# A change to a kernel

A Trainium2 kernel in raw Bass. Each change is traced through the code before it is run; then its result is given, and at the end why.

## The inputs

The reference program's inputs, by name, type and shape:

~~~text
x: float32 [4, 1024, 256]
cond_1024: float32 [4, 256]
ctx_1024: float32 [4, 77, 256]
mask_BxS2_bf1: bool [4, 77]
mask_SxS_bk0: bool [1024, 1024]
L0_xcond_adaLN_W: float32 [256, 2304]
L0_xcond_adaLN_b: float32 [2304]
L0_xcond_norm1_w: float32 [256]
L0_xcond_qkv_W: float32 [256, 768]
L0_xcond_attn_out_W: float32 [256, 256]
L0_xcond_normc_w: float32 [256]
L0_xcond_cq_W: float32 [256, 256]
L0_xcond_ck_W: float32 [256, 256]
L0_xcond_cv_W: float32 [256, 256]
L0_xcond_co_W: float32 [256, 256]
L0_xcond_norm2_w: float32 [256]
L0_xcond_mlp_W1: float32 [256, 1024]
L0_xcond_mlp_b1: float32 [1024]
L0_xcond_mlp_W2: float32 [1024, 256]
L0_xcond_mlp_b2: float32 [256]
L1_xcond_ln_gamma: float32 [256]
L1_xcond_ln_beta: float32 [256]
L1_xcond_Wq: float32 [256, 256]
L1_xcond_Wk: float32 [256, 256]
L1_xcond_Wv: float32 [256, 256]
L1_xcond_router_W: float32 [768, 3]
L1_xcond_router_b: float32 [3]
L1_xcond_e_w1: float32 [3, 768, 512]
L1_xcond_e_b1: float32 [3, 512]
L1_xcond_e_w2: float32 [3, 512, 256]
L1_xcond_e_b2: float32 [3, 256]
L1_xcond_gate_w1: float32 [768, 256]
L1_xcond_gate_b1: float32 [256]
L1_xcond_gate_w2: float32 [256, 256]
L1_xcond_gate_b2: float32 [256]
L1_xcond_out_w: float32 [256, 256]
L1_xcond_out_b: float32 [256]
L2_xcond_W_mod: float32 [256, 1536]
L2_xcond_b_mod: float32 [1536]
L2_xcond_W_qkv: float32 [256, 768]
L2_xcond_b_qkv: float32 [768]
L2_xcond_W_proj: float32 [256, 256]
L2_xcond_b_proj: float32 [256]
L2_xcond_W_qc: float32 [256, 256]
L2_xcond_b_qc: float32 [256]
L2_xcond_W_kvc: float32 [256, 512]
L2_xcond_b_kvc: float32 [512]
L2_xcond_W_cproj: float32 [256, 256]
L2_xcond_b_cproj: float32 [256]
L2_xcond_W_mlp1: float32 [256, 1024]
L2_xcond_b_mlp1: float32 [1024]
L2_xcond_W_mlp2: float32 [1024, 256]
L2_xcond_b_mlp2: float32 [256]
L3_xcond_Wq: float32 [256, 256]
L3_xcond_bq: float32 [256]
L3_xcond_Wkv: float32 [256, 512]
L3_xcond_bkv: float32 [512]
L3_xcond_Wp: float32 [256, 256]
L3_xcond_bp: float32 [256]
L3_xcond_Wss_q: float32 [256, 512]
L3_xcond_bss_q: float32 [512]
L3_xcond_Wss_kv: float32 [256, 512]
L3_xcond_bss_kv: float32 [512]
~~~

## The kernel

This version passes the check below. Parts that the changes do not touch are left out, as marked.

~~~python
from contextlib import ExitStack
import numpy as np
import concourse.bass as bass
from concourse import mybir
F32 = mybir.dt.float32
BF16 = mybir.dt.bfloat16
FP8 = mybir.dt.float8e4
U8 = mybir.dt.uint8
ALU = mybir.AluOpType
ACT = mybir.ActivationFunctionType
AX = mybir.AxisListType
P = 128
NB, SEQ, D = 4, 1024, 256
NT = SEQ // P
KT = D // P
H, HD = 16, 16
HG = 4
NG = H // HG
HALF = 512
NH = SEQ // HALF
NC = 77
CTX = NB * NC
MLP = 4 * D
MT_ = MLP // P
E3, RH = 3, 512
# ... lines 26 to 29 left out
LIVE = 2
LIVE0 = (NT - LIVE) * P
LIVE_N = LIVE * P
MASKED = -float(2 ** 100)
MAX_ROW = (16, 0)
BIAS_ROW = (17, 1)
MOD0, MOD2, MODQ, MODK = 0, 9 * D, 15 * D, 17 * D
MODN = 19 * D
# ... lines 38 to 48 stand in the diff
        ctx.enter_context(nc.allow_non_contiguous_dma(reason="vectors by feature, a few hundred elements each"))
        def sb(name, shape, dt=F32):
            return ctx.enter_context(nc.sbuf_tensor(name, shape, dt))
        def sem(name):
            return ctx.enter_context(nc.semaphore(name))
        X = sb("x_tok", [P, NB * NT, D])
        BIG = sb("big", [P, 16384])
        PR = sb("probs", [P, 8448])
        W = sb("weights", [P, 4096])
        W12 = sb("weights_mlp", [P, 4096])
        XN = sb("xn_tok", [P, NT, D])
        XT = sb("x_T", [P, KT, SEQ])
        OT = sb("o_T", [P, SEQ])
        OTC = sb("o_T_cross", [P, HALF])
        KV = sb("k_v_cross", [P, 1264])
        GB = sb("gates_biases", [P, 7 * D])
        ident = sb("ident", [P, P])
        bigI = sb("ident_masked", [P, P], BF16)
        onesb = sb("ones_b", [P, P], BF16)
        COLS = sb("group_cols", [P, NCOLS])
        EB = sb("group_bias", [P, 6, KT, 2])
        QS = sb("q_scale", [P, 2])
        MODC = sb("mod_cols", [P, MODN // P, NB])
        AB = sb("ln_affine", [P, 8, KT, 2, NB])
        LNW = sb("ln_weights", [P, 5, KT])
        QB = sb("q_bias", [P, 6, KT])
        B1 = sb("mlp_b1", [P, 2, MT_])
        NHLF = sb("eps_tile", [P, 3, NT])
        ST = sb("bn_stats", [P, 3, NT, 6])
        MV = sb("mean_var", [P, 3, NT, 2])
        RS = sb("rstd", [P, 3, NT])
        FEWT = sb("few", [1, 8])
        MHALF = sb("minus_half", [P, NT])
        NMP = sb("max_halves", [P, 2, HG, NT, NH])
        NM = sb("row_max", [P, 4, 160])
        NMC = sb("row_max_cross", [P, NH, KT, 160])
        REC = sb("recip", [P, 2, 4, HG])
        RECC = sb("recip_cross", [P, 2, 4, HG])
        condT = sb("cond_T", [P, KT, NB])
        csT = sb("silu_cond_T", [P, KT, NB])
        AKV = sb("l3_kv_scale", [P, KT, NB])
        CST = sb("ctx_stats", [NC, NB, 6])
        CMV = sb("ctx_mean_var", [NC, NB, 2])
        CRS = sb("ctx_rstd", [NC, 2, NB])
        PS = ctx.enter_context(nc.psum_tensor("ps", [P, 8, HALF], F32))
        QE = BIG[:, 0:4096].rearrange("p (g n) -> p g n", g=NG)
        KE = BIG[:, 4096:8192].rearrange("p (g n) -> p g n", g=NG)
# ... lines 96 to 101 left out
        MQ = PR[:, 4096:6144].bitcast(FP8).rearrange("p (t n) -> p t n", t=NT)
        VS = PR[:, 6144:8448]
# ... lines 104 to 116 left out
        KBF = [KE[:, e, HALF:HALF + LIVE_N] for e in range(2)]
        xnf = XN[:, :, :].rearrange("p a b -> p (a b)")
        MWB = BIG[:, 0:KT * MODN].rearrange("p (k m) -> p k m", k=KT)
        MBIAS = BIG[0:NB, 9728:9728 + MODN]
        MROW = MBIAS
        KCW = PR[:, 0:3072].rearrange("p (l k m) -> p l k m", l=3, k=KT)
        BV3 = PR[:, 3072:3328]
        CTK = W12[0:NC, 0:3072].rearrange("p (v b m) -> p v b m", v=3, b=NB)
        condR = W12[0:NB, 3072:3072 + D]
        CXT = xnf[:, 0:3 * KT * CTX].rearrange("p (v k n) -> p v k n", v=3, k=KT)
        xtf = XT[:, :, :].rearrange("p a b -> p (a b)")
        W1K = xtf[:, 0:512].rearrange("p (k m) -> p k m", k=KT)
# ... lines 129 to 138 stand in the diff
        MRU = GB[0:NB, 1256:1276].bitcast(U8)[:, 0:NC]
        MRF, MRB = GB[0:NB, 1280:1280 + NC], GB[0:NB, 1360:1360 + NC]
        BVC = GB[:, 1536:1792]
        FSUM, FLEFT, FBOTH = OT[0:1, 0:LIVE_N], OT[0:1, LIVE_N:2 * LIVE_N], OT[0:1, 2 * LIVE_N:3 * LIVE_N]
        F_DEAD, F_MIXED, F_LIVE, F_DIFF, F_SUM = (FEWT[0:1, i:i + 1] for i in range(5))
        FEW = FEWT[0:1, 5:6].bitcast(mybir.dt.int32)
# ... lines 145 to 151 left out
        HE = [BIG[:, c:c + 2048].rearrange("p (r n) -> p r n", r=RT) for c in (12288, 14336)]
        GT = [PR[:, c:c + 1024].rearrange("p (r n) -> p r n", r=KT) for c in (0, 1024)]
# ... lines 154 to 176 left out
        KCd = nc.dram_tensor("kc_groups", [3, P, NG, NB, NC], F32, kind="Internal").ap()
        VCd = nc.dram_tensor("vc_rows", [3, NB, NC, 288], F32, kind="Internal").ap()
        MODd = nc.dram_tensor("mod_rows", [NB, MODN], F32, kind="Internal").ap()
        A1d = nc.dram_tensor("l1_scores_w", [P, 1256], F32, kind="Internal").ap()
        named = {}
        def sems(prefix, names):
            for n in names.split():
# ... lines 184 to 192 stand in the diff
        ln_st, ln_mv, ln_ep, ln_rs, ln_norm = sems("l1_ln_", "stats mean_var eps rstd rows")
        (e_mx, e_mxs, e_rl, e_sr, e_pxn, e_r2, e_r3, e_rex, e_r4, e_r5, e_rp, e_hps, e_hsb, e_b0, e_b1, e_b2, e_ops, e_ho, e_tg, e_fd) = sems(
            "e_", "max max_scaled logits recip probs_n r_max r_shift r_exp r_den r_recip r_probs hidden_ps hidden base0 base1 base2 out_ps mixed tanh added")
        w_late, b2_in, cross_w, bv_in, e_yg = sems("", "expert_w_late expert_b2_in cross_w_in bias_v_in e_gated")
        L1_LOADS = E3 * 3 + 9
        y_out = sem("y_out")
        mod_chunks = [(a, min(a + HALF, z)) for lo, z in ((MOD0, MOD2), (MOD2, MODQ), (MODQ, MODK), (MODK, MODN)) for a in range(lo, z, HALF)]
        def at(names, name):
            return names.index(name) + 1
        def colview(ap):
            return ap.rearrange("(c p) -> p c", p=P)
        def rowsview(ap):
            return ap.rearrange("(k p) m -> p k m", p=P)
        def bcast(ap, n=P):
            return ap.rearrange("(a m) -> a m", a=1).broadcast_to([n, ap.shape[0]])
        block = ctx.enter_context(nc.Block())
        L = ["L0_xcond_", "L1_xcond_", "L2_xcond_", "L3_xcond_"]
        L0, L1, L2, L3 = L
        def tiles17(ap):
            return ap.rearrange("p (t n) -> p t n", n=288)[:, :, 0:272].rearrange("p t (h c) -> p t h c", c=17)[:, :, :, HD:HD + 1]
# ... lines 213 to 301 left out
            def at(self, slot):
                q, i = divmod(slot, self.per)
                return self.block(q) + (i,)
# ... lines 305 to 600 left out
        M = Layer1()
# ... lines 602 to 604 left out
        @block.sync
        def _(sp):
# ... lines 607 to 663 stand in the diff
            sp.wait_ge(dve_prep, len(DVE_PREP))
            def region_sp(R):
                pre = L[R.l]
                def gate(b, chunk, dst, done):
                    base = {0: MOD0, 2: MOD2}[R.l]
                    sp.dma_start(dst, MODd[b:b + 1, base + chunk * D:base + (chunk + 1) * D].broadcast_to([P, D])).then_inc(done, 16)
                sp.dma_start(W1, rowsview(io[pre + ("mlp_W1" if R.l == 0 else "W_mlp1")])).then_inc(R.w1_in, 16)
                if R.l == 2:
                    sp.dma_start(BX, bcast(io[L2 + "b_cproj"])).then_inc(R.w1_in, 16)
                    sp.dma_start(B3, bcast(io[L3 + "bp"])).then_inc(R.w1_in, 16)
# ... lines 674 to 751 left out
            sp.dma_start(Wcq, rowsview(io[L2 + "W_qc"])).then_inc(cross_w, 16)
            sp.dma_start(Wco, rowsview(io[L2 + "W_cproj"])).then_inc(cross_w, 16)
            sp.dma_start(Wcq3, rowsview(io[L3 + "Wq"])).then_inc(cross_w, 16)
            sp.dma_start(Wco3, rowsview(io[L3 + "Wp"])).then_inc(cross_w, 16)
# ... lines 756 to 758 left out
        def _(pe):
            def mm(out, lhsT, rhs, first=True, last=True):
                return pe.matmul(out, lhsT, rhs, start=first, stop=last)
            pe.wait_ge(cond_in, 16)
            pe.wait_ge(const_in, 2 * 16)
# ... lines 764 to 801 stand in the diff
                for m in range(KT):
                    for kt in range(KT):
                        last = mm(PS[:, 1 + i * KT + m, 0:CTX], w[:, kt, m * P:(m + 1) * P], CXT[:, 0, kt, :], kt == 0, kt == 1)
            last.then_inc(pe_prep, 1)
            for m in range(KT):
                for kt in range(KT):
                    last = pe.transpose(PS[:, 5, (m * KT + kt) * P:(m * KT + kt + 1) * P], W1Q[:, kt, m * P:(m + 1) * P], ident[:, :])
            last.then_inc(pe_prep, 1)
            pe.wait_ge(dve_prep, at(DVE_PREP, "wq_T"))
            for m in range(KT):
                for kt in range(KT):
# ... lines 813 to 825 stand in the diff
                    n = R.number[key]
                    if n >= 7:
# ... lines 828 to 1196 left out
        def _(dve):
            def step(ins, name):
                ins.then_inc(dve_prep, 1)
                assert done.append(name) is None and DVE_PREP[len(done) - 1] == name, name
            def wait(name):
                dve.wait_ge(dve_prep, at(DVE_PREP, name))
            done = []
            dve.memset(CRS[:, :, :], 0.0)
            dve.memset(NM[:, :, :], 0.0)
            dve.memset(NMC[:, :, :, :], 0.0)
            dve.memset(onesb[:, :], 1.0)
# ... lines 1208 to 1233 stand in the diff
                    dve.wait_ge(pe_prep, at(PE_PREP, "mod_a" if i == 0 else "mod_b"))
# ... lines 1235 to 1246 stand in the diff
                for kt in range(KT):
                    A, B = AB[:, n, kt, 0, :], AB[:, n, kt, 1, :]
                    if n < 3:
                        dve.tensor_scalar(A, MODC[:, scale // P + kt, :], 1.0, LNW[:, n, kt:kt + 1], ALU.add, ALU.mult)
# ... lines 1251 to 1256 left out
                    if n == 3:
                        last = dve.tensor_scalar(B, MODC[:, 0, :], 0.0, LNW[:, 4, kt:kt + 1], ALU.mult, ALU.add)
                    elif n == 5:
                        last = dve.memset(B, 0.0)
# ... lines 1261 to 1339 stand in the diff
            dve.wait_ge(v_zero, 1)
            assert len(done) == len(DVE_PREP)
            few_dve = dve.value_load(FEW)
            def msk(e):
# ... lines 1344 to 1348 left out
            def region_dve(R):
                def normalize(src_bank, out, m, e, qh, rec, own, own_at, last):
                    src = PS[:, src_bank, :].rearrange("p (t j m) -> p t j m", t=4, j=HG)
                    dve.reciprocal(rec, src[:, :, :, HD]).then_inc(own, 1)
                    dve.wait_ge(own, own_at)
                    dst = out[:, 4 * qh:4 * qh + 4, m * P:(m + 1) * P].rearrange("p t (j x d) -> p t j x d", j=HG, x=2)[:, :, :, e, :]
# ... lines 1355 to 1371 left out
                def slot(tok):
# ... lines 1373 to 1380 left out
                    for n in nms:
# ... lines 1382 to 1385 left out
                        dve.scalar_tensor_tensor(q, PS[:, R.bank(key), :], maxrow(g % 2), q, ALU.mult, ALU.add).then_inc(R.frees(key), 1)
# ... lines 1387 to 1390 left out
                def pair_stats(key, n, b, i):
                    dve.wait_ge(*R.freed(key))
                    for t in (2 * i, 2 * i + 1):
                        last = dve.bn_stats(ST[:, R.stats(n, b, 0)[0], t, :], X[:, b * NT + t, :])
                    return last
                def add_rows(key, b, i):
                    x = X[:, b * NT + 2 * i:b * NT + 2 * i + 2, :].rearrange("p a d -> p (a d)")
# ... lines 1398 to 1404 stand in the diff
                    kind = tok[0]
                    if kind == "slot":
                        slot(tok)
                    elif kind == "lnA":
# ... lines 1409 to 1414 stand in the diff
                            last = pair_stats(("m2", b, hf, 1) if i == 3 else ("oP", i - 1, b, 2 * hf + 1), i, b, 2 * hf + 1)
                        last.then_inc(R.ln_st, 1)
# ... lines 1417 to 1420 left out
                    elif kind == "lnB":
# ... lines 1422 to 1424 left out
                        for t in range(4 * hf, 4 * hf + 4):
                            dve.tensor_scalar(XN[:, t, :], X[:, b * NT + t, :], MV[:, par, t, 0:1], RS[:, par, t:t + 1], ALU.subtract, ALU.mult).then_inc(R.ln_norm, 1)
# ... lines 1427 to 1500 left out
                    elif kind == "cm":
                        _, x, b, g, hf = tok
                        for j in range(HG):
                            key, c = tok + (j,), 32 * j + 16 * (1 - g % 2)
                            dve.wait_ge(*R.full(key))
                            if R.l == 2:
                                src = PS[:, R.bank(key), 0:4 * NC].rearrange("p (t a n) -> p t a n", t=2, a=2)
                                dst = NMC[:, hf, g // 2, 32 * j:32 * j + 32].rearrange("p (a c) -> p c a", a=2)[:, 2 * (g % 2):2 * (g % 2) + 2, :]
                            else:
                                src = PS[:, R.bank(key), 0:4 * NC].rearrange("p (t n) -> p t n", t=4)
                                dst = NMC[:, hf, g // 2, c:c + 4]
# ... lines 1512 to 1529 left out
                        if R.l == 2 and qr:
                            pair_stats(("m2", b, hf, 0), 3, b, 2 * hf)
# ... lines 1532 to 1539 stand in the diff
            with dve.Else():
                region_dve(GENR)
            def layer1_dve():
                for tok in M.order:
                    kind = tok[0]
                    if kind == "pro":
# ... lines 1546 to 1548 left out
                        dve.tensor_tensor(ANC, ps, ANB.rearrange("p (m a) -> p m a", a=1).broadcast_to([P, 14, NB]), ALU.add).then_inc(M.frees(tok + (0,)), 1)
# ... lines 1550 to 1659 left out
        def _(act):
# ... lines 1661 to 1749 left out
            def layer1_act():
                for tok in M.order:
# ... lines 1752 to 1779 left out
                    elif kind in ("G", "E"):
# ... lines 1781 to 1783 left out
                        for r in range(KT if kind == "G" else RT):
                            q = 14 * h + r + (0 if kind == "G" else 2 + 4 * tok[3])
                            dst = GT[hf][:, r, :] if kind == "G" else HE[(3 * h + tok[3]) % 2][:, r, :]
# ... lines 1787 to 1794 left out
                    elif kind == "F2":
# ... lines 1796 to 1798 left out
                        act.activation(TG[:, k % 2, :], TG[:, k % 2, :], ACT.Tanh, scale=0.5).then_inc(e_tg, 1)
# ... lines 1800 to 1802 left out
        def _(pool):
            pool.wait_ge(const_in, 2 * 16)
            pool.tensor_scalar(bigI[:, :], ident[:, :], MASKED, 0.0, ALU.mult, ALU.add)
# ... lines 1806 to 1813 stand in the diff
                dst = Wrot[:, kt, :].rearrange("p (h a d) -> p h a d", a=2, d=HD // 2)
# ... lines 1815 to 1830 stand in the diff
                def add_bias(i, b, hf, bias):
                    pool.wait_ge(R.ln_norm, 4 * R.lns[i, b, hf] + 4)
                    x = X[:, b * NT + 4 * hf:b * NT + 4 * hf + 4, :]
                    pool.tensor_tensor(x, x, rows(bias, 4), ALU.add).then_inc(R.biased, 1)
                def gate_out(b):
                    pool.wait_ge(R.o_in, (3 if R.l == 2 else 2) * 16 * (b + 1))
                    pool.tensor_tensor(Wo, Wo, rows(GA, KT), ALU.mult).then_inc(R.o_g, 1)
                    if R.l == 2:
                        pool.tensor_tensor(BA, BA, GA, ALU.mult).then_inc(R.ba_g, 1)
# ... lines 1840 to 1916 left out
    io = {n: nc.dram_tensor(f"in_{n}", a.shape, mybir.dt.from_np(a.dtype), kind="ExternalInput").ap() for n, a in arrays.items()}
# ... lines 1918 to 1921 left out
~~~

## The check

Each version is built for the chip and then run in the instruction-level simulator with its race detector on. The run must end, and the outputs must be finite and agree with the reference within bounds. A version can fail by a data race, a semaphore race, a deadlock, NaN or inf, wrong values, a read of memory that it has not written, or a refusal by the build. The simulator fills memory that was never written with NaN and refuses most reads of bytes that still belong to an earlier tile.

## Change 1, to the kernel above

~~~diff
--- before.py
+++ after.py
@@ -38,11 +38,12 @@
 LN_EPS = [1e-5, 1e-5, 1e-5, 1e-5, 1e-6, 1e-6, 1e-6, 1e-5]
 C_MSK, C_MAX, C_BIAS, C_SUM = 0, 2, 4, 6
 NCOLS = 8
-POOL_VS, POOL_WROT, POOL_EPS, POOL_CTX, POOL_VCS, POOL_VS2 = 1, 3, 5, 7, 8, 10
-PE_PREP = ["cond_T", "mask_sum", "mod_a", "mod_b", "mod_T", "ctx_T", "kc", "l1_kv", "wq_T", "l1_a", "vc_0", "vc_1", "vc_2"]
-DVE_PREP = (["zeros", "cond_T"] + [f"mask_{t}" for t in range(NT)]
-            + ["few_sums", "few_dead", "few_live", "few_left", "few_both", "few_mixed", "few_diff", "few_total", "few", "mod_a", "mod_b", "key_bias", "mod_T", "ab", "q_scale", "eb", "ctx_stats", "ctx_rows", "ctx_T",
-               "kc_live", "kc", "kc_rows", "l1_kv", "wq_T", "l1_a", "vc_0", "vc_1", "vc_2", "mask_row_f", "mask_row"])
+POOL_VS, POOL_VCS, POOL_ONES, POOL_EPS, POOL_CTX, POOL_WROT, POOL_AKV = 1, 2, 3, 5, 7, 8, 9
+PE_PREP = ["cond_T", "ctx_T", "kc", "l1_kv", "wq_T", "l1_a", "vc_0", "vc_1", "mod_a", "mod_b", "mod_T", "mask_sum", "kc_2", "vc_2"]
+DVE_PREP = (["zeros", "cond_T", "q_scale", "ctx_stats", "ctx_rows", "eb", "ctx_T", "kc_live", "kc", "kc_rows", "l1_kv", "wq_T", "l1_a", "vc_0", "vc_1", "mod_a", "mod_b"]
+            + [f"mask_{t}" for t in range(NT)]
+            + ["mod_T", "ab", "ctx_2", "few_sums", "few_dead", "few_live", "few_left", "few_both", "few_mixed", "few_diff", "few_total", "few", "key_bias",
+               "kc_2", "vc_2", "mask_row_f", "mask_row"])
 def pixart_kernel(nc, io):
     ctx = ExitStack()
     with ctx:
@@ -129,10 +130,12 @@
         W1V = xtf[:, 512:1024].rearrange("p (k m) -> p k m", k=KT)
         W1Q = xtf[:, 1024:1536].rearrange("p (k m) -> p k m", k=KT)
         W1QT = xtf[:, 1536:2048].rearrange("p (k m) -> p k m", k=KT)
-        KCF = BIG[:, 0:3 * NG * CTX].rearrange("p (l g b n) -> p l g b n", l=3, g=NG, b=NB)
-        VCS = BIG[0:NC, 5888:5888 + NB * 288].rearrange("p (b n) -> p b n", b=NB)
+        later = X[:, NT:NB * NT, :].rearrange("p a b -> p (a b)")
+        KCF = later[:, 0:3 * NG * CTX].rearrange("p (l g b n) -> p l g b n", l=3, g=NG, b=NB)
+        VCA = later[0:NC, 3696:3696 + 2 * NB * 288]
+        VCS = [VCA[:, c:c + NB * 288].rearrange("p (b n) -> p b n", b=NB) for c in (0, NB * 288)]
         K1T = OT[:, 0:KT * CTX].rearrange("p (k n) -> p k n", k=KT)
-        MKU = xnf.bitcast(U8).rearrange("p (t n) -> p t n", t=NT)
+        MKU = W12[:, 0:2048].bitcast(U8).rearrange("p (t n) -> p t n", t=NT)
         LIVB, LIVU = OTC[:, 0:CTX], OTC[:, 320:320 + NC].bitcast(U8)
         A1 = GB[:, 0:640].rearrange("p (k b n) -> p k b n", k=KT, b=NB)
         V1T = GB[:, 640:1256].rearrange("p (k b n) -> p k b n", k=KT, b=NB)
@@ -184,9 +187,9 @@
                 if prefix + n not in named:
                     named[prefix + n] = sem(prefix + n)
             return [named[prefix + n] for n in names.split()]
-        x_in, cond_in, modw_in, ctx_in, l1w_in, const_in, small_in = sems("", "x_in cond_in mod_w_in ctx_in l1_w_in const_in small_in")
+        x_in, x_rest_in, cond_in, modw_in, ctx_in, kcw_in, l1w_in, const_in, small_in = sems("", "x_in x_rest_in cond_in mod_w_in ctx_in kc_w_in l1_w_in const_in small_in")
         mask_in = sems("mask_in_", "first second")
-        maskrow_in, kc_out, vc_out, mod_out, mrow_out, a1_out, a1_in = sems("", "mask_row_in kc_out vc_out mod_out mask_row_out a1_out a1_in")
+        maskrow_in, kc_out, vc0_out, vc_out, mod_out, mrow_out, a1_out, a1_in = sems("", "mask_row_in kc_out vc_out_first vc_out mod_out mask_row_out a1_out a1_in")
         pe_prep, dve_prep, pool_prep, act_prep, pool_go = sems("", "pe_prep dve_prep pool_prep act_prep ctx_mean_var")
         w_in = [sem(f"w_in{l}") for l in range(3)]
         cs_in, v_zero = sems("", "cos_sin_in v_zeroed")
@@ -607,57 +610,65 @@
             sp.dma_start(condR, io["cond_1024"]).then_inc(cond_in, 16)
             sp.dma_start(ident[:, :], io["ident"]).then_inc(const_in, 16)
             sp.dma_start(COLS[:, :], io["group_cols"]).then_inc(const_in, 16)
-            for t in range(0, NT, 4):
-                sp.dma_start(MKU[:, t:t + 4, :], io["self_mask"][t * P:(t + 4) * P, :].rearrange("(t p) k -> p t k", p=P)).then_inc(mask_in[t // 4], 16)
+            sp.dma_start(CTK[:, 0], io["ctx_1024"].rearrange("b s d -> s b d")).then_inc(ctx_in, 16)
+            for i, ap in enumerate((io[L2 + "b_qkv"][0:D], io[L2 + "b_qc"], io[L3 + "bq"], io[L2 + "b_qkv"][D:2 * D], io[L2 + "b_kvc"][0:D], io[L3 + "bkv"][0:D])):
+                sp.dma_start(QB[:, i, :], colview(ap)).then_inc(small_in, 16)
+            for i, n in enumerate((L0 + "norm1_w", L0 + "normc_w", L0 + "norm2_w", L1 + "ln_gamma", L1 + "ln_beta")):
+                sp.dma_start(LNW[:, i, :], colview(io[n])).then_inc(small_in, 16)
+            sp.dma_start(B1[:, 0, :], colview(io[L0 + "mlp_b1"])).then_inc(small_in, 16)
+            sp.dma_start(B1[:, 1, :], colview(io[L2 + "b_mlp1"])).then_inc(small_in, 16)
+            sp.dma_start(BVC, bcast(io[L2 + "b_kvc"][D:2 * D])).then_inc(small_in, 16)
+            sp.dma_start(BV3, bcast(io[L3 + "bkv"][D:2 * D])).then_inc(small_in, 16)
+            sp.dma_start(MRU, io["cross_mask"]).then_inc(maskrow_in, 16)
+            sp.dma_start(LIVU, io["cross_mask"].rearrange("(a b) n -> a (b n)", a=1).broadcast_to([P, CTX])).then_inc(maskrow_in, 16)
+            sp.dma_start(KCW[:, 0, :, 0:D], rowsview(io[L0 + "ck_W"])).then_inc(kcw_in, 16)
+            sp.dma_start(KCW[:, 0, :, D:2 * D], rowsview(io[L0 + "cv_W"])).then_inc(kcw_in, 16)
+            sp.dma_start(KCW[:, 1], rowsview(io[L2 + "W_kvc"])).then_inc(kcw_in, 16)
+            sp.dma_start(KCW[:, 2], rowsview(io[L3 + "Wkv"])).then_inc(kcw_in, 16)
+            for w, n in ((W1K, "Wk"), (W1V, "Wv"), (W1Q, "Wq")):
+                sp.dma_start(w, rowsview(io[L1 + n])).then_inc(l1w_in, 16)
+            for b in range(NB):
+                sp.dma_start(A1[:, :, b, NC:NC + E3], rowsview(io[L1 + "router_W"][0:D, :])).then_inc(l1w_in, 16)
             sp.dma_start(MWB[:, :, MOD0:MOD2], rowsview(io[L0 + "adaLN_W"])).then_inc(modw_in, 16)
             sp.dma_start(MWB[:, :, MOD2:MODQ], rowsview(io[L2 + "W_mod"])).then_inc(modw_in, 16)
             sp.dma_start(MWB[:, :, MODQ:MODK], rowsview(io[L3 + "Wss_q"])).then_inc(modw_in, 16)
             sp.dma_start(MWB[:, :, MODK:MODN], rowsview(io[L3 + "Wss_kv"])).then_inc(modw_in, 16)
             for a, z, n in ((MOD0, MOD2, L0 + "adaLN_b"), (MOD2, MODQ, L2 + "b_mod"), (MODQ, MODK, L3 + "bss_q"), (MODK, MODN, L3 + "bss_kv")):
                 sp.dma_start(MBIAS[:, a:z], bcast(io[n], NB)).then_inc(modw_in, 16)
-            sp.dma_start(CTK[:, 0], io["ctx_1024"].rearrange("b s d -> s b d")).then_inc(ctx_in, 16)
-            for i, n in enumerate((L0 + "norm1_w", L0 + "normc_w", L0 + "norm2_w", L1 + "ln_gamma", L1 + "ln_beta")):
-                sp.dma_start(LNW[:, i, :], colview(io[n])).then_inc(small_in, 16)
-            for i, ap in enumerate((io[L2 + "b_qkv"][0:D], io[L2 + "b_qc"], io[L3 + "bq"], io[L2 + "b_qkv"][D:2 * D], io[L2 + "b_kvc"][0:D], io[L3 + "bkv"][0:D])):
-                sp.dma_start(QB[:, i, :], colview(ap)).then_inc(small_in, 16)
-            sp.dma_start(B1[:, 0, :], colview(io[L0 + "mlp_b1"])).then_inc(small_in, 16)
-            sp.dma_start(B1[:, 1, :], colview(io[L2 + "b_mlp1"])).then_inc(small_in, 16)
-            sp.dma_start(BVC, bcast(io[L2 + "b_kvc"][D:2 * D])).then_inc(small_in, 16)
-            sp.dma_start(BV3, bcast(io[L3 + "bkv"][D:2 * D])).then_inc(small_in, 16)
-            sp.dma_start(MRU, io["cross_mask"]).then_inc(maskrow_in, 16)
-            sp.dma_start(LIVU, io["cross_mask"].rearrange("(a b) n -> a (b n)", a=1).broadcast_to([P, CTX])).then_inc(maskrow_in, 16)
-            sp.dma_start(KCW[:, 0, :, 0:D], rowsview(io[L0 + "ck_W"])).then_inc(ctx_in, 16)
-            sp.dma_start(KCW[:, 0, :, D:2 * D], rowsview(io[L0 + "cv_W"])).then_inc(ctx_in, 16)
-            sp.dma_start(KCW[:, 1], rowsview(io[L2 + "W_kvc"])).then_inc(ctx_in, 16)
-            sp.dma_start(KCW[:, 2], rowsview(io[L3 + "Wkv"])).then_inc(ctx_in, 16)
-            for w, n in ((W1K, "Wk"), (W1V, "Wv"), (W1Q, "Wq")):
-                sp.dma_start(w, rowsview(io[L1 + n])).then_inc(l1w_in, 16)
-            for b in range(NB):
-                sp.dma_start(A1[:, :, b, NC:NC + E3], rowsview(io[L1 + "router_W"][0:D, :])).then_inc(l1w_in, 16)
-            for b in range(NB):
-                sp.dma_start(X[:, b * NT:(b + 1) * NT, :], io["x"][b].rearrange("(t p) d -> p t d", p=P)).then_inc(x_in, 16)
             sp.dma_start(Wqkv, rowsview(io[L0 + "qkv_W"])).then_inc(w_in[0], 16)
             sp.dma_start(Wcq, rowsview(io[L0 + "cq_W"])).then_inc(w_in[0], 16)
+            sp.wait_ge(pe_prep, at(PE_PREP, "ctx_T"))
+            for t in range(0, NT, 4):
+                sp.dma_start(MKU[:, t:t + 4, :], io["self_mask"][t * P:(t + 4) * P, :].rearrange("(t p) k -> p t k", p=P)).then_inc(mask_in[t // 4], 16)
+            sp.dma_start(X[:, 0:NT, :], io["x"][0].rearrange("(t p) d -> p t d", p=P)).then_inc(x_in, 16)
             sp.wait_ge(v_zero, 1)
             sp.dma_start(VS[:, 1152:1664], io["cos"]).then_inc(cs_in, 16)
             sp.dma_start(VS[:, 1664:2176], io["sin"]).then_inc(cs_in, 16)
-            sp.wait_ge(dve_prep, at(DVE_PREP, "mod_b"))
-            sp.dma_start(MODd, MROW).then_inc(mod_out, 16)
             sp.wait_ge(dve_prep, at(DVE_PREP, "kc_rows"))
-            for l in range(3):
+            for l in range(2):
                 sp.dma_start(KCd[l], KCF[:, l]).then_inc(kc_out, 16)
             sp.wait_ge(dve_prep, at(DVE_PREP, "l1_a"))
             sp.dma_start(A1d, GB[:, 0:1256]).then_inc(a1_out, 16)
-            for l in range(3):
-                sp.wait_ge(dve_prep, at(DVE_PREP, f"vc_{l}"))
-                sp.dma_start(VCd[l].rearrange("b p n -> p b n"), VCS).then_inc(vc_out, 16)
+            sp.wait_ge(dve_prep, at(DVE_PREP, "vc_0"))
+            sp.dma_start(VCd[0].rearrange("b p n -> p b n"), VCS[0]).then_inc(vc0_out, 16)
+            sp.wait_ge(dve_prep, at(DVE_PREP, "vc_1"))
+            sp.dma_start(VCd[1].rearrange("b p n -> p b n"), VCS[1]).then_inc(vc_out, 16)
+            sp.wait_ge(dve_prep, at(DVE_PREP, "mod_b"))
+            sp.dma_start(MODd, MROW).then_inc(mod_out, 16)
+            sp.wait_ge(dve_prep, at(DVE_PREP, "kc_2"))
+            sp.dma_start(KCd[2], KCF[:, 2]).then_inc(kc_out, 16)
+            sp.wait_ge(dve_prep, at(DVE_PREP, "vc_2"))
+            sp.dma_start(VCd[2].rearrange("b p n -> p b n"), VCS[0]).then_inc(vc_out, 16)
             sp.wait_ge(dve_prep, at(DVE_PREP, "mask_row"))
             sp.wait_ge(kc_out, 3 * 16)
             for g in range(NG):
                 rows = KCd[0].rearrange("(j r) g b n -> r g b j n", j=HG)[BIAS_ROW[g % 2], g]
                 sp.dma_start(rows, MRB.rearrange("b (a n) -> b a n", a=1).broadcast_to([NB, HG, NC])).then_inc(mrow_out, 16)
+            sp.wait_ge(vc0_out, 16)
+            sp.wait_ge(vc_out, 2 * 16)
+            for b in range(1, NB):
+                sp.dma_start(X[:, b * NT:(b + 1) * NT, :], io["x"][b].rearrange("(t p) d -> p t d", p=P)).then_inc(x_rest_in, 16)
             sp.wait_ge(mod_out, 16)
-            sp.wait_ge(vc_out, 3 * 16)
             sp.wait_ge(a1_out, 16)
             sp.wait_ge(mrow_out, NG * 16)
             sp.wait_ge(pe_prep, len(PE_PREP))
@@ -764,38 +775,26 @@
             for kt in range(KT):
                 last = pe.transpose(PS[:, 0, kt * NB:(kt + 1) * NB], condR[:, kt * P:(kt + 1) * P], ident[0:NB, 0:NB])
             last.then_inc(pe_prep, 1)
-            for t in range(NT):
-                pe.wait_ge(dve_prep, at(DVE_PREP, f"mask_{t}"))
-                for hf in range(NH):
-                    last = mm(PS[:, 6 + hf, :], onesb[:, :], MQ[:, t, hf * HALF:(hf + 1) * HALF], t == 0, t == NT - 1)
-            last.then_inc(pe_prep, 1)
-            pe.wait_ge(modw_in, 8 * 16)
-            pe.wait_ge(dve_prep, at(DVE_PREP, "cond_T"))
-            pe.wait_ge(act_prep, 1)
-            for i in range(10):
-                if i == 5:
-                    pe.wait_ge(dve_prep, at(DVE_PREP, "mod_a"))
-                lo, hi = mod_chunks[i]
-                for kt in range(KT):
-                    last = mm(PS[0:NB, 1 + i % 5, 0:hi - lo], (condT if hi <= MOD2 else csT)[:, kt, :], MWB[:, kt, lo:hi], kt == 0, kt == 1)
-                if i in (4, 9):
-                    last.then_inc(pe_prep, 1)
-            pe.wait_ge(dve_prep, at(DVE_PREP, "mod_b"))
-            for c in range(MODN // P):
-                last = pe.transpose(PS[:, 0, c * NB:(c + 1) * NB], MROW[:, c * P:(c + 1) * P], ident[0:NB, 0:NB])
-            last.then_inc(pe_prep, 1)
             pe.wait_ge(dve_prep, at(DVE_PREP, "ctx_rows"))
             for v in range(3):
                 for kt in range(KT):
                     for b in range(NB):
                         last = pe.transpose(PS[:, 1 + v * KT + kt, b * NC:(b + 1) * NC], CTK[:, v, b, kt * P:(kt + 1) * P], ident[0:NC, 0:NC])
             last.then_inc(pe_prep, 1)
-            pe.wait_ge(dve_prep, at(DVE_PREP, "ctx_T"))
-            for l in range(3):
+            def keys(l, bank):
                 for m in range(KT):
                     for kt in range(KT):
-                        last = mm(PS[:, 1 + l * KT + m, 0:CTX], KCW[:, l, kt, m * P:(m + 1) * P], CXT[:, l, kt, :], kt == 0, kt == 1)
-            last.then_inc(pe_prep, 1)
+                        last = mm(PS[:, bank + m, 0:CTX], KCW[:, l, kt, m * P:(m + 1) * P], CXT[:, l, kt, :], kt == 0, kt == 1)
+                return last
+            def values(l, bank):
+                for b in range(NB):
+                    for kt in range(KT):
+                        last = mm(PS[0:NC, bank + b // 2, (b % 2) * D:(b % 2 + 1) * D], CXT[:, l, kt, b * NC:(b + 1) * NC], KCW[:, l, kt, D:2 * D], kt == 0, kt == 1)
+                return last
+            pe.wait_ge(dve_prep, at(DVE_PREP, "ctx_T"))
+            pe.wait_ge(kcw_in, 4 * 16)
+            keys(0, 1)
+            keys(1, 3).then_inc(pe_prep, 1)
             pe.wait_ge(dve_prep, at(DVE_PREP, "kc"))
             pe.wait_ge(l1w_in, 7 * 16)
             for i, w in enumerate((W1K, W1V)):
@@ -813,13 +812,32 @@
                     last = mm(PS[:, 6 + m, 0:CTX], W1QT[:, kt, m * P:(m + 1) * P], K1T[:, kt, :], kt == 0, kt == 1)
             last.then_inc(pe_prep, 1)
             pe.wait_ge(dve_prep, at(DVE_PREP, "l1_kv"))
-            for l in range(3):
-                if l:
-                    pe.wait_ge(dve_prep, at(DVE_PREP, f"vc_{l - 1}"))
-                for b in range(NB):
-                    for kt in range(KT):
-                        last = mm(PS[0:NC, 1 + b // 2, (b % 2) * D:(b % 2 + 1) * D], CXT[:, l, kt, b * NC:(b + 1) * NC], KCW[:, l, kt, D:2 * D], kt == 0, kt == 1)
-                last.then_inc(pe_prep, 1)
+            values(0, 1).then_inc(pe_prep, 1)
+            values(1, 3).then_inc(pe_prep, 1)
+            pe.wait_ge(modw_in, 8 * 16)
+            pe.wait_ge(act_prep, 1)
+            pe.wait_ge(dve_prep, at(DVE_PREP, "vc_1"))
+            for i in range(10):
+                if i == 5:
+                    pe.wait_ge(dve_prep, at(DVE_PREP, "mod_a"))
+                lo, hi = mod_chunks[i]
+                for kt in range(KT):
+                    last = mm(PS[0:NB, 1 + i % 5, 0:hi - lo], (condT if hi <= MOD2 else csT)[:, kt, :], MWB[:, kt, lo:hi], kt == 0, kt == 1)
+                if i in (4, 9):
+                    last.then_inc(pe_prep, 1)
+            pe.wait_ge(dve_prep, at(DVE_PREP, "mod_b"))
+            for c in range(MODN // P):
+                last = pe.transpose(PS[:, 0, c * NB:(c + 1) * NB], MROW[:, c * P:(c + 1) * P], ident[0:NB, 0:NB])
+            last.then_inc(pe_prep, 1)
+            pe.wait_ge(dve_prep, at(DVE_PREP, "l1_a"))
+            for t in range(NT):
+                pe.wait_ge(dve_prep, at(DVE_PREP, f"mask_{t}"))
+                for hf in range(NH):
+                    last = mm(PS[:, 6 + hf, :], onesb[:, :], MQ[:, t, hf * HALF:(hf + 1) * HALF], t == 0, t == NT - 1)
+            last.then_inc(pe_prep, 1)
+            pe.wait_ge(dve_prep, at(DVE_PREP, "ctx_2"))
+            keys(2, 1).then_inc(pe_prep, 1)
+            values(2, 3).then_inc(pe_prep, 1)
             few_pe = pe.value_load(FEW)
             def region_pe(R):
                 def take(key):
@@ -1208,26 +1226,79 @@
             step(dve.memset(MHALF[:, :], -0.5), "zeros")
             dve.wait_ge(pe_prep, at(PE_PREP, "cond_T"))
             step(dve.tensor_copy(condT[:, :, :], PS[:, 0, 0:KT * NB].rearrange("p (k b) -> p k b", k=KT)), "cond_T")
-            for t in range(NT):
-                dve.wait_ge(mask_in[t // 4], 16)
-                step(dve.tensor_scalar(MQ[:, t, :], MKU[:, t, :], -1.0, 1.0, ALU.mult, ALU.add, saturate=False), f"mask_{t}")
-            dve.wait_ge(pe_prep, at(PE_PREP, "mask_sum"))
             dve.wait_ge(const_in, 2 * 16)
-            step(dve.tensor_copy(FSUM, PS[0:1, 7, LIVE_N:HALF]), "few_sums")
-            step(dve.tensor_reduce(F_DEAD, PS[0:1, 6:8, :].rearrange("p a n -> p (a n)")[:, 0:LIVE0], AX.X, ALU.min), "few_dead")
-            step(dve.tensor_reduce(F_LIVE, PS[0:1, 7, LIVE_N:HALF], AX.X, ALU.min), "few_live")
-            wait("few_sums")
-            step(dve.tensor_scalar(FLEFT, FSUM, -1.0, float(SEQ), ALU.mult, ALU.add), "few_left")
-            wait("few_left")
-            step(dve.tensor_tensor(FBOTH, FLEFT, FSUM, ALU.mult), "few_both")
-            wait("few_both")
-            step(dve.tensor_reduce(F_MIXED, FBOTH, AX.X, ALU.max), "few_mixed")
-            wait("few_mixed")
-            step(dve.tensor_tensor(F_DIFF, F_MIXED, F_DEAD, ALU.subtract), "few_diff")
-            wait("few_diff")
-            step(dve.scalar_tensor_tensor(F_SUM, F_DIFF, float(SEQ), F_LIVE, ALU.add, ALU.add), "few_total")
-            wait("few_total")
-            step(dve.tensor_scalar(FEW, F_SUM, 0.0, None, ALU.is_equal), "few")
+            step(dve.tensor_tensor(QS[:, :], COLS[:, C_MSK:C_MSK + 2], COLS[:, C_MAX:C_MAX + 2], ALU.add), "q_scale")
+            dve.wait_ge(ctx_in, 16)
+            for b in range(NB):
+                last = dve.bn_stats(CST[:, b, :], CTK[:, 0, b, :])
+            step(last, "ctx_stats")
+            wait("ctx_stats")
+            for b in range(NB):
+                last = dve.bn_aggr(CMV[:, b, :], CST[:, b, :])
+            last.then_inc(pool_go, 1)
+            dve.wait_ge(pool_go, 1)
+            dve.wait_ge(pool_prep, POOL_CTX)
+            for v in range(2):
+                for b in range(NB):
+                    last = dve.tensor_scalar(CTK[:, 1 + v, b, :], CTK[:, 0, b, :], CMV[:, b, 0:1], CRS[:, v, b:b + 1], ALU.subtract, ALU.mult)
+            step(last, "ctx_rows")
+            dve.wait_ge(small_in, 15 * 16)
+            wait("q_scale")
+            for e in range(2):
+                for lo, hi, scale, col in ((0, 1, COLS[:, C_MSK + e:C_MSK + e + 1], C_BIAS), (1, 3, QS[:, e:e + 1], C_BIAS), (3, 6, COLS[:, C_MSK + e:C_MSK + e + 1], C_MAX)):
+                    last = dve.tensor_scalar(EB[:, lo:hi, :, e], QB[:, lo:hi, :], scale, COLS[:, col + e:col + e + 1], ALU.mult, ALU.add)
+            step(last, "eb")
+            dve.wait_ge(pe_prep, at(PE_PREP, "ctx_T"))
+            for v in range(3):
+                for kt in range(KT):
+                    last = dve.tensor_copy(CXT[:, v, kt, :], PS[:, 1 + v * KT + kt, 0:CTX])
+            step(last, "ctx_T")
+            def keys(l, bank):
+                for m in range(KT):
+                    for e in range(2):
+                        src, dst = PS[:, bank + m, 0:CTX], KCF[:, l, 2 * m + (1 - e if l else e), :, :].rearrange("p b n -> p (b n)")
+                        msk = COLS[:, C_MSK + e:C_MSK + e + 1]
+                        if l == 0:
+                            last = dve.scalar_tensor_tensor(dst, src, msk, LIVB, ALU.mult, ALU.mult)
+                        else:
+                            last = dve.tensor_scalar(dst, src, msk, EB[:, 3 + l, m, e:e + 1], ALU.mult, ALU.add)
+                return last
+            def values(l, bank, buffer):
+                for b in range(NB):
+                    src = PS[0:NC, bank + b // 2, (b % 2) * D:(b % 2 + 1) * D].rearrange("p (h d) -> p h d", h=H)
+                    dst = buffer[:, b, 0:272].rearrange("p (h c) -> p h c", c=17)[:, :, 0:HD]
+                    if l == 0:
+                        last = dve.tensor_copy(dst, src)
+                    else:
+                        last = dve.tensor_tensor(dst, src, (BVC, BV3)[l - 1][0:NC, :].rearrange("p (h d) -> p h d", h=H), ALU.add)
+                return last
+            dve.wait_ge(maskrow_in, 2 * 16)
+            step(dve.tensor_copy(LIVB, LIVU), "kc_live")
+            wait("kc_live")
+            wait("eb")
+            dve.wait_ge(pe_prep, at(PE_PREP, "kc"))
+            keys(0, 1)
+            step(keys(1, 3), "kc")
+            wait("kc")
+            for g in range(NG):
+                dst = KCF[:, 0, g, :, :].rearrange("p b n -> p (b n)")
+                last = dve.tensor_scalar(dst, dst, COLS[:, C_MAX + g % 2:C_MAX + g % 2 + 1], None, ALU.add)
+            step(last, "kc_rows")
+            dve.wait_ge(pe_prep, at(PE_PREP, "l1_kv"))
+            for m in range(KT):
+                dve.tensor_copy(K1T[:, m, :], PS[:, 1 + m, 0:CTX])
+                last = dve.tensor_copy(V1T[:, m, :, :], PS[:, 3 + m, 0:CTX].rearrange("p (b n) -> p b n", b=NB))
+            step(last, "l1_kv")
+            dve.wait_ge(pe_prep, at(PE_PREP, "wq_T"))
+            step(dve.tensor_copy(W1QT.rearrange("p k m -> p (k m)"), PS[:, 5, :]), "wq_T")
+            dve.wait_ge(pe_prep, at(PE_PREP, "l1_a"))
+            for m in range(KT):
+                last = dve.tensor_copy(A1[:, m, :, 0:NC], PS[:, 6 + m, 0:CTX].rearrange("p (b n) -> p b n", b=NB))
+            step(last, "l1_a")
+            dve.wait_ge(pool_prep, POOL_ONES)
+            for l in range(2):
+                dve.wait_ge(pe_prep, at(PE_PREP, f"vc_{l}"))
+                step(values(l, 1 + 2 * l, VCS[l]), f"vc_{l}")
             dve.wait_ge(modw_in, 8 * 16)
             for i, (lo, hi) in enumerate(mod_chunks):
                 if i in (0, 5):
@@ -1235,12 +1306,11 @@
                 last = dve.tensor_tensor(MROW[:, lo:hi], PS[0:NB, 1 + i % 5, 0:hi - lo], MBIAS[:, lo:hi], ALU.add)
                 if i in (4, 9):
                     step(last, "mod_a" if i == 4 else "mod_b")
-            for e in range(2):
-                last = dve.tensor_scalar(KBF[e], PS[:, 7, LIVE_N:HALF], COLS[:, C_SUM + e:C_SUM + e + 1], COLS[:, C_MAX + e:C_MAX + e + 1], ALU.mult, ALU.add)
-            step(last, "key_bias")
+            for t in range(NT):
+                dve.wait_ge(mask_in[t // 4], 16)
+                step(dve.tensor_scalar(MQ[:, t, :], MKU[:, t, :], -1.0, 1.0, ALU.mult, ALU.add, saturate=False), f"mask_{t}")
             dve.wait_ge(pe_prep, at(PE_PREP, "mod_T"))
             step(dve.tensor_copy(MODC[:, :, :], PS[:, 0, 0:MODN // P * NB].rearrange("p (c b) -> p c b", b=NB)), "mod_T")
-            dve.wait_ge(small_in, 15 * 16)
             wait("mod_T")
             for n, scale, shift in ((0, MOD0 + D, MOD0), (1, MOD0 + 4 * D, MOD0 + 3 * D), (2, MOD0 + 7 * D, MOD0 + 6 * D), (3, None, None),
                                     (4, MOD2 + D, MOD2), (5, None, None), (6, MOD2 + 4 * D, MOD2 + 3 * D), (7, MODQ, MODQ + D)):
@@ -1261,79 +1331,37 @@
                     else:
                         last = dve.tensor_copy(B, MODC[:, shift // P + kt, :])
             step(last, "ab")
-            step(dve.tensor_tensor(QS[:, :], COLS[:, C_MSK:C_MSK + 2], COLS[:, C_MAX:C_MAX + 2], ALU.add), "q_scale")
-            wait("q_scale")
+            dve.wait_ge(pool_prep, POOL_AKV)
+            wait("ctx_T")
+            for kt in range(KT):
+                for b in range(NB):
+                    c = CXT[:, 2, kt, b * NC:(b + 1) * NC]
+                    last = dve.tensor_scalar(c, c, AKV[:, kt, b:b + 1], MODC[:, (MODK + D) // P + kt, b:b + 1], ALU.mult, ALU.add)
+            step(last, "ctx_2")
+            dve.wait_ge(pe_prep, at(PE_PREP, "mask_sum"))
+            step(dve.tensor_copy(FSUM, PS[0:1, 7, LIVE_N:HALF]), "few_sums")
+            step(dve.tensor_reduce(F_DEAD, PS[0:1, 6:8, :].rearrange("p a n -> p (a n)")[:, 0:LIVE0], AX.X, ALU.min), "few_dead")
+            step(dve.tensor_reduce(F_LIVE, PS[0:1, 7, LIVE_N:HALF], AX.X, ALU.min), "few_live")
+            wait("few_sums")
+            step(dve.tensor_scalar(FLEFT, FSUM, -1.0, float(SEQ), ALU.mult, ALU.add), "few_left")
+            wait("few_left")
+            step(dve.tensor_tensor(FBOTH, FLEFT, FSUM, ALU.mult), "few_both")
+            wait("few_both")
+            step(dve.tensor_reduce(F_MIXED, FBOTH, AX.X, ALU.max), "few_mixed")
+            wait("few_mixed")
+            step(dve.tensor_tensor(F_DIFF, F_MIXED, F_DEAD, ALU.subtract), "few_diff")
+            wait("few_diff")
+            step(dve.scalar_tensor_tensor(F_SUM, F_DIFF, float(SEQ), F_LIVE, ALU.add, ALU.add), "few_total")
+            wait("few_total")
+            step(dve.tensor_scalar(FEW, F_SUM, 0.0, None, ALU.is_equal), "few")
             for e in range(2):
-                for lo, hi, scale, col in ((0, 1, COLS[:, C_MSK + e:C_MSK + e + 1], C_BIAS), (1, 3, QS[:, e:e + 1], C_BIAS), (3, 6, COLS[:, C_MSK + e:C_MSK + e + 1], C_MAX)):
-                    last = dve.tensor_scalar(EB[:, lo:hi, :, e], QB[:, lo:hi, :], scale, COLS[:, col + e:col + e + 1], ALU.mult, ALU.add)
-            step(last, "eb")
-            dve.wait_ge(ctx_in, 5 * 16)
-            for b in range(NB):
-                last = dve.bn_stats(CST[:, b, :], CTK[:, 0, b, :])
-            step(last, "ctx_stats")
-            wait("ctx_stats")
-            for b in range(NB):
-                last = dve.bn_aggr(CMV[:, b, :], CST[:, b, :])
-            last.then_inc(pool_go, 1)
-            dve.wait_ge(pool_go, 1)
-            dve.wait_ge(pool_prep, POOL_CTX)
-            for v in range(2):
-                for b in range(NB):
-                    last = dve.tensor_scalar(CTK[:, 1 + v, b, :], CTK[:, 0, b, :], CMV[:, b, 0:1], CRS[:, v, b:b + 1], ALU.subtract, ALU.mult)
-            step(last, "ctx_rows")
-            dve.wait_ge(pe_prep, at(PE_PREP, "ctx_T"))
-            for kt in range(KT):
-                dve.tensor_copy(CXT[:, 0, kt, :], PS[:, 1 + kt, 0:CTX])
-                dve.tensor_copy(CXT[:, 1, kt, :], PS[:, 1 + KT + kt, 0:CTX])
-                for b in range(NB):
-                    last = dve.tensor_scalar(CXT[:, 2, kt, b * NC:(b + 1) * NC], PS[:, 1 + 2 * KT + kt, b * NC:(b + 1) * NC], AKV[:, kt, b:b + 1],
-                                             MODC[:, (MODK + D) // P + kt, b:b + 1], ALU.mult, ALU.add)
-            step(last, "ctx_T")
-            dve.wait_ge(maskrow_in, 2 * 16)
-            step(dve.tensor_copy(LIVB, LIVU), "kc_live")
-            wait("kc_live")
-            wait("eb")
-            dve.wait_ge(pe_prep, at(PE_PREP, "kc"))
-            for l in range(3):
-                for m in range(KT):
-                    for e in range(2):
-                        src, dst = PS[:, 1 + l * KT + m, 0:CTX], KCF[:, l, 2 * m + (1 - e if l else e), :, :].rearrange("p b n -> p (b n)")
-                        msk = COLS[:, C_MSK + e:C_MSK + e + 1]
-                        if l == 0:
-                            last = dve.scalar_tensor_tensor(dst, src, msk, LIVB, ALU.mult, ALU.mult)
-                        else:
-                            last = dve.tensor_scalar(dst, src, msk, EB[:, 3 + l, m, e:e + 1], ALU.mult, ALU.add)
-            step(last, "kc")
-            wait("kc")
-            for g in range(NG):
-                dst = KCF[:, 0, g, :, :].rearrange("p b n -> p (b n)")
-                last = dve.tensor_scalar(dst, dst, COLS[:, C_MAX + g % 2:C_MAX + g % 2 + 1], None, ALU.add)
-            step(last, "kc_rows")
-            dve.wait_ge(pe_prep, at(PE_PREP, "l1_kv"))
-            for m in range(KT):
-                dve.tensor_copy(K1T[:, m, :], PS[:, 1 + m, 0:CTX])
-                last = dve.tensor_copy(V1T[:, m, :, :], PS[:, 3 + m, 0:CTX].rearrange("p (b n) -> p b n", b=NB))
-            step(last, "l1_kv")
-            dve.wait_ge(pe_prep, at(PE_PREP, "wq_T"))
-            step(dve.tensor_copy(W1QT.rearrange("p k m -> p (k m)"), PS[:, 5, :]), "wq_T")
-            dve.wait_ge(pe_prep, at(PE_PREP, "l1_a"))
-            for m in range(KT):
-                last = dve.tensor_copy(A1[:, m, :, 0:NC], PS[:, 6 + m, 0:CTX].rearrange("p (b n) -> p b n", b=NB))
-            step(last, "l1_a")
-            for l in range(3):
-                dve.wait_ge(pe_prep, at(PE_PREP, f"vc_{l}"))
-                if l == 0:
-                    dve.wait_ge(pool_prep, POOL_VCS + 1)
-                if l:
-                    dve.wait_ge(vc_out, l * 16)
-                for b in range(NB):
-                    src = PS[0:NC, 1 + b // 2, (b % 2) * D:(b % 2 + 1) * D].rearrange("p (h d) -> p h d", h=H)
-                    dst = VCS[:, b, 0:272].rearrange("p (h c) -> p h c", c=17)[:, :, 0:HD]
-                    if l == 0:
-                        last = dve.tensor_copy(dst, src)
-                    else:
-                        last = dve.tensor_tensor(dst, src, (BVC, BV3)[l - 1][0:NC, :].rearrange("p (h d) -> p h d", h=H), ALU.add)
-                step(last, f"vc_{l}")
+                last = dve.tensor_scalar(KBF[e], PS[:, 7, LIVE_N:HALF], COLS[:, C_SUM + e:C_SUM + e + 1], COLS[:, C_MAX + e:C_MAX + e + 1], ALU.mult, ALU.add)
+            step(last, "key_bias")
+            dve.wait_ge(pe_prep, at(PE_PREP, "kc_2"))
+            step(keys(2, 1), "kc_2")
+            dve.wait_ge(pe_prep, at(PE_PREP, "vc_2"))
+            dve.wait_ge(vc0_out, 16)
+            step(values(2, 3, VCS[0]), "vc_2")
             step(dve.tensor_copy(MRF, MRU), "mask_row_f")
             wait("mask_row_f")
             step(dve.tensor_scalar(MRB, MRF, 1.0, -MASKED, ALU.subtract, ALU.mult), "mask_row")
@@ -1398,7 +1426,7 @@
                     dve.wait_ge(*R.full(key))
                     dve.tensor_tensor(x, PS[:, R.bank(key), :], x, ALU.add).then_inc(R.frees(key), 1)
                 if R.l == 0:
-                    dve.wait_ge(x_in, NB * 16)
+                    dve.wait_ge(x_in, 16)
                 if R.masked:
                     dve.wait_ge(R.ones, 1)
                 for tok in R.order:
@@ -1409,6 +1437,8 @@
                         _, i, b, hf = tok
                         n, (par, tiles) = R.lns[tok[1:]], R.stats(*tok[1:])
                         if i == 0:
+                            if R.l == 0 and b:
+                                dve.wait_ge(x_rest_in, (NB - 1) * 16)
                             for t in range(4 * hf, 4 * hf + 4):
                                 last = dve.bn_stats(ST[:, par, t, :], X[:, b * NT + t, :])
                         else:
@@ -1532,8 +1562,6 @@
                 for key in R.closing():
                     dve.wait_ge(*R.freed(key))
             dve.wait_ge(dve_prep, len(DVE_PREP))
-            dve.wait_ge(kc_out, 3 * 16)
-            dve.wait_ge(vc_out, 3 * 16)
             dve.wait_ge(mod_out, 16)
             with dve.If(few_dve == 1):
                 region_dve(FEWR)
@@ -1806,8 +1834,15 @@
             pool.memset(VS, 0.0).then_inc(pool_prep, 1)
             pool.wait_ge(pool_prep, POOL_VS)
             pool.memset(tiles17(VS), 1.0).then_inc(v_zero, 1)
-            pool.wait_ge(dve_prep, at(DVE_PREP, "mod_T"))
-            pool.tensor_scalar(AKV[:, :, :], MODC[:, MODK // P:MODK // P + KT, :], 1.0, 0.0, ALU.add, ALU.add).then_inc(pool_prep, 1)
+            pool.memset(VCA, 0.0).then_inc(pool_prep, 1)
+            pool.wait_ge(pool_prep, POOL_VCS)
+            pool.memset(tiles17(VCA), 1.0).then_inc(pool_prep, 1)
+            pool.wait_ge(pool_go, 1)
+            for v, eps in enumerate((1e-6, 1e-5)):
+                pool.tensor_scalar(CRS[:, v, :], CMV[:, :, 1], eps, 0.0, ALU.add, ALU.add).then_inc(pool_prep, 1)
+            pool.wait_ge(pool_prep, POOL_EPS)
+            for v in range(2):
+                pool.tensor_tensor(CRS[:, v, :], CRS[:, v, :], MHALF[0:NC, 0:NB], ALU.pow).then_inc(pool_prep, 1)
             pool.wait_ge(w_in[0], 2 * 16)
             for kt in range(KT):
                 src = Wqkv[:, kt, 0:2 * D].rearrange("p (h a d) -> p h a d", a=2, d=HD // 2)
@@ -1815,16 +1850,8 @@
                 pool.tensor_scalar(dst[:, :, 0, :], src[:, :, 1, :], -1.0, 0.0, ALU.mult, ALU.add)
                 last = pool.tensor_copy(dst[:, :, 1, :], src[:, :, 0, :])
             last.then_inc(pool_prep, 1)
-            pool.wait_ge(pool_go, 1)
-            for v, eps in enumerate((1e-6, 1e-5)):
-                pool.tensor_scalar(CRS[:, v, :], CMV[:, :, 1], eps, 0.0, ALU.add, ALU.add).then_inc(pool_prep, 1)
-            pool.wait_ge(pool_prep, POOL_EPS)
-            for v in range(2):
-                pool.tensor_tensor(CRS[:, v, :], CRS[:, v, :], MHALF[0:NC, 0:NB], ALU.pow).then_inc(pool_prep, 1)
-            pool.wait_ge(dve_prep, at(DVE_PREP, "mod_b"))
-            pool.memset(VCS, 0.0).then_inc(pool_prep, 1)
-            pool.wait_ge(pool_prep, POOL_VCS)
-            pool.memset(tiles17(BIG[0:NC, 5888:5888 + NB * 288]), 1.0).then_inc(pool_prep, 1)
+            pool.wait_ge(dve_prep, at(DVE_PREP, "mod_T"))
+            pool.tensor_scalar(AKV[:, :, :], MODC[:, MODK // P:MODK // P + KT, :], 1.0, 0.0, ALU.add, ALU.add).then_inc(pool_prep, 1)
             def rows(ap, n):
                 return ap.rearrange("p (a d) -> p a d", a=1).broadcast_to([P, n, D])
             def region_pool(R):
~~~

### Trace

1. The diff, hunk by hunk.
   - Constants: `POOL_*` renumbered; `PE_PREP` now has 14 names; `DVE_PREP` reordered, with `ctx_2` and `kc_2` added.
   - Views: KCF and VCS move from BIG into `later` (X, batches 1 to 3). VCS becomes two buffers inside VCA. MKU moves from XN to W12.
   - Semaphores: `x_rest_in`, `kcw_in` and `vc0_out` are added.
   - sync: loads reordered; the mask load waits for PE `ctx_T`; stores split; X is loaded in two parts.
   - PE: context work first, then mod, then mask sum, then `kc_2` and `vc_2`. Banks 0 to 7.
   - DVE: the same reordering; `few_*` and `key_bias` move late; the waits on `kc_out` and `vc_out` before the regions go away; `x_in` becomes 16, and `x_rest_in` is waited for at b > 0.
   - Pool: VCA fill early, CRS, Wrot, then AKV last.

2. Pool counts. The VS memset gives 1 and the VCA memset 2 (`POOL_VCS`). The ones give 3 (`POOL_ONES`), eps 4 and 5 (`POOL_EPS`), pow 6 and 7 (`POOL_CTX`), Wrot 8, AKV 9 (`POOL_AKV`). All match. Pool reads MHALF after `pool_go`. That increment is on a `bn_aggr` issued behind `wait("ctx_stats")`, a count of 4, which includes "zeros". MHALF is therefore written.

3. Sizes. `later` holds 24*256 = 6144 columns. KCF takes 3*4*308 = 3696. VCA runs from 3696 to 6000. `tiles17(VCA)` splits 2304 = 8*288. MKU is 2048 fp32 columns = 8192 bytes = 8*1024, which fits; condR starts at 3072.

4. Does the mask DMA overwrite CTK (W12 0:3072)? DVE finishes with CTK at `ctx_rows`, PE waits for that before its transposes, and sync waits `at(PE_PREP, "ctx_T")`. Closed.

5. DMA counts. `small_in` gets 6+5+2+2 = 15. `l1w_in` gets 3+4 = 7, `modw_in` 4+4 = 8, `kcw_in` 4 and `ctx_in` 1. Each printed wait asks for the full total. `vc_out` gets the stores of VCd[1] and VCd[2], and the wait is 2*16. `vc0_out` has one store, so VCS[0] is safe to reuse after `dve.wait_ge(vc0_out, 16)`.

6. PSUM banks.
   - `ctx_T` fills banks 1 to 6, and DVE empties all of them at its `ctx_T`. `keys(0, 1)` and `keys(1, 3)` then write 1 to 4 behind that wait.
   - `l1_kv` reuses 1 to 4 after DVE `kc`. `wq_T` uses bank 5 and `l1_a` banks 6 and 7.
   - `values(0, 1)` and `values(1, 3)` write 1,2 and 3,4 behind DVE `l1_kv`. DVE can read 1,2 while PE writes 3,4, which are separate banks.
   - Mod chunk 0 writes bank 1 behind DVE `vc_1`. Chunk 5 writes bank 1 again behind `mod_a`. Chunk 9 writes bank 5. `mod_T` goes to bank 0, emptied at `cond_T`.
   - The mask sum writes 6 and 7 behind DVE `l1_a`: t = 0 starts, t = 4 adds, t = 7 ends, each behind `mask_t`.
   - `keys(2, 1)` and `values(2, 3)` follow `ctx_2`, later than `mod_b`, so banks 1 to 4 are free while DVE reads 6 and 7. No bank conflict.

7. DVE order against `DVE_PREP`. The steps run through `vc_1`, `mod_a`, `mod_b`, eight masks, `mod_T`, `ab`, `ctx_2`, the nine few steps, `key_bias`, `kc_2`, `vc_2` and the two mask rows. By position `mod_b` is 17, `mask_7` 25, `mod_T` 26, `ab` 27, `ctx_2` 28, `few_sums` 29, `few` 37, `key_bias` 38, `vc_2` 40. The assertion holds. PE increments also follow `PE_PREP`: `vc_1` is 8, `mod_T` 11, `mask_sum` 12, `kc_2` 13, `vc_2` 14.

8. Cycle? DVE `ctx_2` needs pool AKV. That needs DVE `mod_T` and `w_in[0]`, whose loads are issued before sync's first wait. The PE mask sum needs mask DMAs behind PE `ctx_T`. DVE writes the masks before waiting for PE `mod_T`, and PE reaches `mod_T` after only `mod_b`. No cycle among the printed lines.

9. Overlays. FSUM, FLEFT and FBOTH lie in OT 0:768 over K1T (0:616). PE read K1T for `l1_a`, and DVE starts them behind `mask_sum`, which is later. KBF lies in BIG inside MWB (0:9728), and is written after `mod_b`, when PE has finished with MWB. `ctx_2` rewrites CXT[2] in place behind `wait("ctx_T")`, and no PE matmul reads CXT[2] before `keys(2, 1)`.

10. X. Batches 1 to 3 are loaded behind `kc_out` 48, `vc0_out` 16 and `vc_out` 32, so the stores have read KCF and VCA. Batch 0 is outside `later`. In the DVE region, lnA with i = 0 and b > 0 waits for `x_rest_in` 48. Closed for the printed readers.

11. Which waits did moving the few steps and dropping the old PE loop take away from other readers of their results? FEW is column 5 of FEWT, written by DVE in `step(dve.tensor_scalar(FEW, F_SUM, 0.0, None, ALU.is_equal), "few")`. The printed readers are `few_pe = pe.value_load(FEW)` and `few_dve = dve.value_load(FEW)`.

12. The DVE reader comes after `wait("mask_row_f")`, a count beyond 37. That one is ordered.

13. The PE reader before the change: PE's last wait was `pe.wait_ge(dve_prep, at(DVE_PREP, f"vc_{l - 1}"))` with l = 2, thus `vc_1`, which stood after `few` in the old list. That wait covered the write.

14. The PE reader after the change has these lines before it, contiguous in the hunk: `pe.wait_ge(dve_prep, at(DVE_PREP, "ctx_2"))`, `keys(2, 1).then_inc(pe_prep, 1)`, `values(2, 3).then_inc(pe_prep, 1)`, `few_pe = pe.value_load(FEW)`. The highest `dve_prep` value PE has waited for is 28, and FEW lands at 37. `keys` and `values` on PE contain no wait. No other semaphore fills the gap: `modw_in`, `kcw_in`, `l1w_in` and `act_prep` say nothing about `few`.

15. Could something indirect order it? DVE reaches `few` after waiting for PE `mask_sum` (12), which orders DVE after PE and not the reverse. The DVE waits for `kc_2` and `vc_2` also point that way. "The Trainium Architecture — The Big Picture" page of the Trainium skill states that engines run in parallel and synchronize only through semaphores. The write and the load are therefore unordered.

16. Timing. From `ctx_2` DVE has nine small steps, most of them separated by waits on its own semaphore. PE has 4 + 8 matmuls to issue. The PSUM page of the Trainium skill says the sequencer waits for earlier engine instructions only to be dispatched. If the load is handled by the sequencer, it need not wait for those matmuls, and it can plausibly read FEW before it is written. It would then meet a word that is not yet written, and on a chip PE could choose another region than DVE. That is a consequence of the same fault.

17. Remaining places. The value loads of FEW on ACT and Pool, if any, are in left-out lines. Sync waits for `mask_row` before its region, so it is covered.

18. Weighing. Counts, banks, overlays and the X reload all close. One fault stands on every schedule: PE reads FEW with `dve_prep` known only to be 28, while DVE writes it at step 37. A race detector should report that pair. A stale or unwritten read, or a hang through mismatched branches, ranks behind it. The forecast is a data race on the `few` flag.

Verdict before the run: it fails with a data race (chance of passing: 4 in 100).

### Result

The version read memory that it had not written, or went out of bounds.

~~~text
RuntimeError: Attempt to read data for sbuf tensor few (id: 32) accessed memory that's uninitialized
~~~

## Trying a fix

Step 14 found this fault: tensor `few` in the message is FEWT, and FEW is its column 5. PE loads it with `dve_prep` known only to be 28, against step 37. PE needs the missing wait for `few`, directly before its load; `keys(2, 1)` and `values(2, 3)` need not wait for it.

~~~diff
--- before.py
+++ after.py
@@ -839,4 +839,5 @@
             keys(2, 1).then_inc(pe_prep, 1)
             values(2, 3).then_inc(pe_prep, 1)
+            pe.wait_ge(dve_prep, at(DVE_PREP, "few"))
             few_pe = pe.value_load(FEW)
             def region_pe(R):
~~~

The wait for 37 puts the DVE write of FEW before the PE load. It closes no cycle: DVE reaches `few` after `mask_sum`, which PE has issued earlier, and the later DVE waits for `kc_2` and `vc_2` are met by matmuls issued before the new wait. No count changes. What remains is a reader of FEW on ACT or Pool in left-out lines, or a region hazard that the early stop hid. A pass is likely. Chance of passing: 80 in 100.

The patched version passed the check.

The pass confirms that the PE load was the reader that met the unwritten word; the patched version was not run on a chip. The patch cures the fault: the load now follows its write. It gives up only that the load could start before the flag was ready, and both PE matmul groups are still issued first. The forecast's reader on ACT or Pool is a guess at left-out lines. No printed line shows another place to mend.

## Why change 1 failed

The skill's architecture page has the rule: engines run in parallel and synchronize only through semaphores, so a load on one engine needs a wait that covers the write on another. Before the change, the PE waits for `mod_a` and later for `vc_1`, both behind `few` in the old list, gave that order without being meant for it. A chip would be harmed too: PE could load a stale word and branch otherwise than DVE (not run).

The trace in hindsight. The trace found the cause in steps 11 to 15, and steps 12 to 14 hold on a recount. The error is in step 18: "A race detector should report that pair. A stale or unwritten read ... ranks behind it." It assumed that a missing order is reported as a race, and did not ask which check meets the pair first. Step 16 had the answer and set it aside as "a consequence of the same fault".

The printed code pointed to an unwritten read. No printed line fills column 5 beforehand: F_DEAD to F_SUM are columns 0 to 4, and `few` is the only printed write of FEW. PE issues 4 + 8 matmuls after `ctx_2`, while DVE runs nine small steps, six of them behind waits on its own semaphore. When the load runs first, there is no write yet to conflict with, only unwritten bytes; that this is why the race detector stayed silent is likely, not shown. The places that steps 3 to 10 closed gave no trouble in the patched version.

To carry over. When steps are reordered, check for each read of another engine's result, a `value_load` included, that some wait still orders it after the write, directly or through a chain of other semaphores. If the load runs before the only write of the word in the simulated run, expect a report of an unwritten read rather than of a race.
